# A change to a kernel

A Trainium2 kernel in Tile for eight cores. Each change is traced through the code before it is run; then its result is given, and at the end why.

## The inputs

From the reference program:

~~~python
kernel_name = 'mk_adaln_d1_jaxref_r4_cea15e'
~~~

The reference program's inputs, by name, type and shape, before any split over the cores:

~~~text
L0_attn_x: bfloat16 [4, 1024, 256]
L0_attn_wq: bfloat16 [256, 256]
L0_attn_wk: bfloat16 [256, 256]
L0_attn_wv: bfloat16 [256, 256]
L0_attn_wo: bfloat16 [256, 256]
L0_ffn_router_w: bfloat16 [256, 8]
L0_ffn_router_b: bfloat16 [8]
L0_ffn_w1: bfloat16 [8, 256, 1024]
L0_ffn_b1: bfloat16 [8, 1024]
L0_ffn_w2: bfloat16 [8, 1024, 256]
L0_ffn_b2: bfloat16 [8, 256]
L0_c: bfloat16 [4, 256]
L0_wmod: bfloat16 [256, 1536]
~~~

## The kernel

This version passes the check below. Parts that the changes do not touch are left out, as marked.

~~~python
import contextlib
from concourse import bass, mybir
from concourse.libnrt import PhysicalAddress
from concourse.replica_groups import logical_to_physical_core_id
from concourse.kernels.custom_comms.operand import get_peer_info
BF = mybir.dt.bfloat16
F32 = mybir.dt.float32
ALU = mybir.AluOpType
ACT = mybir.ActivationFunctionType
AX = mybir.AxisListType
PSUM = bass.MemoryType.PSUM
ENGS = [mybir.EngineType.PE, mybir.EngineType.Activation, mybir.EngineType.DVE, mybir.EngineType.Pool,
        mybir.EngineType.SP]
POOL = [mybir.EngineType.Pool]
GROUP = [list(range(8))]
BIG = 128.0
NT = 8
NO = 4
NH = 8
E = 8
KSEL = 512
ROUNDS = 5
CAP = 96
NRES = 4
def input_shard_spec():
    return {
        "L0_attn_x": (("core_a", "core_b"), None, None),
        "L0_c": (("core_a", "core_b"), None),
        "L0_attn_wq": ("hbm", None),
        "L0_attn_wk": ("hbm", None),
        "L0_attn_wv": ("hbm", None),
    }
def _peer(arm, r):
    phys = logical_to_physical_core_id(arm.logical - arm.logical % 8 + r, arm.node_id_4)
    return PhysicalAddress.from_phys(phys, node_id=arm.node_id_4)
def _ndma(info):
    return bin(info.peer_dma_mask).count("1")
def kernel(tc, ins, outs):
# ... lines 39 to 44 left out
    with contextlib.ExitStack() as st:
        cst = st.enter_context(tc.tile_pool(name="cst", bufs=1))
        wk_ = st.enter_context(tc.tile_pool(name="wk", bufs=2))
        ast = st.enter_context(contextlib.ExitStack())
        atp = ast.enter_context(tc.tile_pool(name="atp", bufs=1))
        wa_ = ast.enter_context(tc.tile_pool(name="wa", bufs=3))
        ep = ast.enter_context(tc.tile_pool(name="ep", bufs=4))
        psA = ast.enter_context(tc.tile_pool(name="psA", bufs=2, space=PSUM))
        def pst():
            return psA.tile([128, 512], F32, name="pt_", tag="t")
        def pstb():
            return psA.tile([128, 1024], BF, name="ptb_", tag="t")
        def psS():
            return psA.tile([128, 2, 512], F32, name="pS", tag="S")
        x_sb = atp.tile([128, NT, 256], BF, name="x_sb", tag="Tx_sb")
        xv = x[0].rearrange("(t p) d -> p t d", p=128)
        wmod = atp.tile([128, 2, 1536], BF, name="wmod")
        cT = atp.tile([128, 2], BF, name="cT")
        wqkv = atp.tile([128, 3, 256], BF, name="wqkv")
        wo = atp.tile([128, 2, 256], BF, name="wo")
        rw = cst.tile([128, 2, 8], BF, name="rw")
        rb = cst.tile([128, 8], BF, name="rb")
        b1n = atp.tile([64, 128], BF, name="b1n")
        b2n = cst.tile([16, 256], BF, name="b2n")
        b2g = cst.tile([16, 2, 256], BF, name="b2g")
        x_own = atp.tile([128, NO, 256], BF, name="x_own")
        wmv = ins["L0_wmod"][:, :].rearrange("(k p) n -> p k n", p=128)
        a.dma_start(out=cT[:], in_=ins["L0_c"][0].rearrange("(k p) -> p k", p=128))
        sy.dma_start(out=wmod[:, :, 0:512], in_=wmv[:, :, 0:512])
        a.dma_start(out=x_sb[:, 0:4, :], in_=xv[:, 0:4, :])
        for i, n in enumerate(("L0_attn_wq", "L0_attn_wk", "L0_attn_wv")):
# ... lines 76 to 90 left out
        w1 = [cst.tile([128, 2, 1024], BF, name=f"w1{e}") for e in range(NRES)]
        w2 = [cst.tile([128, 8, 256], BF, name=f"w2{e}") for e in range(NRES)]
        for e in range(NRES):
            sy.dma_start(out=w1[e][:], in_=ins["L0_ffn_w1"][e].rearrange("(k p) f -> p k f", p=128))
            sy.dma_start(out=w2[e][:], in_=ins["L0_ffn_w2"][e].rearrange("(t p) h -> p t h", p=128))
        def asel(ap, pattern, op, fill, base, cm):
            g.affine_select(out=ap, in_=ap, pattern=pattern, compare_op=op, fill=fill, base=base, channel_multiplier=cm)
        ident = cst.tile([128, 128], BF, name="ident")
        g.memset(ident[:], 0.0)
        asel(ident[:], [[-1, 128]], ALU.not_equal, 1.0, 0, 1)
        eps = cst.tile([128, NT], F32, name="eps")
        v.memset(eps[:], -0.5)
        parc = cst.tile([128, 1], F32, name="parc")
        v.tensor_copy(parc[:], eps[:, bass.ds(par_v, 1)])
        nbig = cst.tile([128, 1], F32, name="nbig")
        v.memset(nbig[:], -BIG)
        zrow = atp.tile([1, 272], BF, name="zrow")
        v.memset(zrow[:], 0.0)
        ones = cst.tile([128, 512], BF, name="ones")
        v.memset(ones[:], 1.0)
        tri = atp.tile([128, 128], BF, name="tri")
        hm = atp.tile([128, NH], BF, name="hm")
        hm2 = atp.tile([128, 4], BF, name="hm2")
        kg = atp.tile([128, 2, 128], BF, name="kg")
        rk = atp.tile([128, 2, 128], BF, name="rk")
        a0g = atp.tile([128, 2, 128], BF, name="a0g")
        hmf = atp.tile([128, NH], F32, name="hmf")
        selM = atp.tile([128, 4, 128], BF, name="selM")
        krow = atp.tile([128, 1], F32, name="krow")
        stri = cst.tile([128, 128], BF, name="stri")
        penF = atp.tile([128, 128], BF, name="penF")
        penD = atp.tile([128, 128], BF, name="penD")
        penN = atp.tile([128, 128], BF, name="penN")
        iota1 = cst.tile([128, 128], BF, name="iota1")
        zsq = atp.tile([128, 128], BF, name="zsq")
        rank = cst.tile([1, 1], mybir.dt.int32, name="rank")
        zidx = atp.tile([128, 128], F32, name="zidx")
        iota16 = cst.tile([128, 16], F32, name="iota16")
        vx = atp.tile([128, NT, NH, 17], BF, name="vx")
        sels = {n: atp.tile([128, 4, 128], BF, name=f"sel{n}") for n in "VKQN"}
# ... lines 131 to 162 left out
        big = cst.tile([128, NO, 8, 256], BF, name="big")
        KT = atp.tile([128, 4, 1024], BF, name="KT", tag="TKT")
        QT = atp.tile([128, 4, 1024], BF, name="QT")
# ... lines 166 to 168 left out
        stt = atp.tile([128, NT, 6], F32, name="stt")
        mv = atp.tile([128, NT, 2], F32, name="mv")
        rstd = atp.tile([128, NT], F32, name="rstd")
        xT = atp.tile([128, 2, 1024], BF, name="xT", tag="TxT")
        def turn(hf):
            pt = psA.tile([128, 2, 1024], BF, name="pT", tag="S")
            for k in range(2):
                for t in range(4):
                    pe.transpose(pt[:, k, t * 128:(t + 1) * 128], x_sb[:, hf * 4 + t, k * 128:(k + 1) * 128], ident[:])
                if k and hf == 0:
                    v.tensor_copy(xT[:, k, 0:512], pt[:, k, 0:512])
                else:
                    a.activation(xT[:, k, hf * 512:(hf + 1) * 512], pt[:, k, 0:512], ACT.Copy)
        def stats(hf):
            tl = range(hf * 4, hf * 4 + 4)
            sl = slice(hf * 4, hf * 4 + 4)
            for t in tl:
                v.bn_stats(stt[:, t, :], x_sb[:, t, :])
                v.bn_aggr(mv[:, t, :], stt[:, t, :])
            v.tensor_scalar(rstd[:, sl], mv[:, sl, 1], 1e-5, None, op0=ALU.add)
            g.tensor_tensor(rstd[:, sl], rstd[:, sl], eps[:, sl], op=ALU.pow)
        modT = atp.tile([128, 10], F32, name="modT")
        sc1 = atp.tile([128, 2], F32, name="sc1")
        scb = atp.tile([128, 2], BF, name="scb")
# ... lines 193 to 196 left out
        def mod_cols(lo, hi):
            p = pst()
            for m in range(lo, hi):
                for k in range(2):
                    pe.matmul(p[:, m:m + 1], wmod[:, k, m * 128:(m + 1) * 128], scb[:, k:k + 1],
                              start=(k == 0), stop=(k == 1))
            v.tensor_copy(modT[:, lo:hi], p[:, lo:hi])
# ... lines 204 to 206 left out
        wT = atp.tile([128, 2, 384], BF, name="wT")
        wf = atp.tile([128, 2, 384], F32, name="wf", tag="Twf")
        wh = atp.tile([128, 2, 2, 384], BF, name="wh", tag="Twh")
        c2b = atp.tile([128, 384], F32, name="c2b")
        mh = atp.tile([128, 4], BF, name="mh")
        ml = atp.tile([128, 4], BF, name="ml")
        for i in range(3):
# ... lines 214 to 216 left out
            a.activation(wT[:, :, i * 128:(i + 1) * 128], pw[:, 0:256].rearrange("p (k n) -> p k n", k=2),
                         ACT.Copy, scale=0.25 if i == 0 else 1.0)
        def mod_rows(w, scale):
            c = slice(2 * w, 2 * w + 2)
            v.tensor_scalar(mh[:, c], modT[:, c], scale, None, op0=ALU.mult)
            v.scalar_tensor_tensor(ml[:, c], modT[:, c], scale, mh[:, c], op0=ALU.mult, op1=ALU.subtract)
            p = pst()
            for k in range(2):
                for hl in range(2):
                    pe.matmul(p[:, 0:384], (mh, ml)[hl][:, 2 * w + k:2 * w + k + 1].broadcast_to([128, 128]), wT[:, k, :],
                              start=(k + hl == 0), stop=(k + hl == 2))
            return p
# ... lines 229 to 236 left out
        sp = atp.tile([128, NT, 256], BF, name="sp")
        sgk = atp.tile([128, NT, 128], BF, name="sgk")
        mkp = atp.tile([128, NT, 24, 16], BF, name="mkp")
        kT = atp.tile([128, 1024], BF, name="kT")
        qT = atp.tile([128, 1024], BF, name="qT")
        skT = atp.tile([128, 1024], BF, name="skT")
        sqT = atp.tile([128, 1024], BF, name="sqT")
        oq = atp.tile([128, 1024], BF, name="oq")
        pmx = atp.tile([128, 1024], BF, name="pmx")
        pmn = atp.tile([128, 1024], BF, name="pmn")
        qm = atp.tile([128, 1024], BF, name="qm", tag="Tqm")
        ZQ = atp.tile([128, 2, 1024], BF, name="ZQ")
        tot0 = atp.tile([128, 2, 1], F32, name="tot0")
        ends_ = atp.tile([128, 2, 2, 4], F32, name="ends")
        over_ = atp.tile([128, 2, 4], BF, name="over")
        flg = atp.tile([1, 65], mybir.dt.int32, name="flg")
        wz = atp.tile([128, NT, NH], F32, name="wz")
        a0m = atp.tile([128, NH, 128], BF, name="a0m", tag="Ta0m")
        kTm = atp.tile([128, NH, 128], BF, name="kTm", tag="TkTm")
        def project(t):
# ... lines 257 to 261 left out
            mx = wa_.tile([128, 24], F32, name="mx")
            aj = wa_.tile([128, 24, 16], F32, name="aj")
            cj = wa_.tile([128, 24, 16], F32, name="cj")
# ... lines 265 to 273 left out
        def features(hf):
# ... lines 275 to 285 left out
            q1 = wa_.tile([128, 512], BF, name="q1", bufs=1)
            q2 = wa_.tile([128, 512], BF, name="q2", bufs=1)
# ... lines 288 to 291 left out
        def keys(hf, b2):
            s_ = slice(hf * 512, hf * 512 + 512)
            p2 = psS() if hf == 0 else None
            for b in (2 * b2, 2 * b2 + 1):
                p = p2[:, b % 2, :] if hf == 0 else pst()[:]
                pe.matmul(p, sels["V"][:, b, :], kT[:, s_], start=True, stop=False)
                pe.matmul(p, sels["K"][:, b, :], skT[:, s_], start=False, stop=True)
                if hf == 1:
                    a.activation(KT[:, b, s_], p, ACT.Identity, bias=krow[:, 0:1])
            if hf == 0:
                a.activation(KT[:, 2 * b2:2 * b2 + 2, s_], p2[:], ACT.Identity, bias=krow[:, 0:1])
        def queries(hf, b2):
            s_ = slice(hf * 512, hf * 512 + 512)
            p2 = psS() if hf == 0 else None
            for b in (2 * b2, 2 * b2 + 1):
                p = p2[:, b % 2, :] if hf == 0 else pst()[:]
                pe.matmul(p, sels["V"][:, b, :], qT[:, s_], start=True, stop=False)
                pe.matmul(p, sels["Q"][:, b, :], sqT[:, s_], start=False, stop=False)
                pe.matmul(p, selM[:, b, :], qm[:, s_], start=False, stop=True)
                if b % 2:
                    v.tensor_copy(QT[:, b, s_], p)
                else:
                    a.activation(QT[:, b, s_], p, ACT.Copy)
        def counts(hf):
# ... lines 316 to 319 left out
            for w in range(2):
                cn = pst()
                for t in range(4):
                    T = hf * 4 + t
# ... lines 324 to 327 left out
                t1 = wa_.tile([128, 512], BF, name=f"t{w}", bufs=1)
                fac = (oq, sqT)[w][:, s_]
                if hf == 0:
                    v.tensor_copy(tot0[:, w, :], cn[:, 511:512])
                    v.tensor_tensor(t1[:], cn[:], fac, op=ALU.mult)
                    if w == 0:
                        a0 = wa_.tile([128, 128], F32, name="a0")
# ... lines 335 to 348 left out
            if hf == 0:
                ok = wa_.tile([128, 128], BF, name="ok")
# ... lines 351 to 379 left out
        def zero_weights(hf):
            p = pst()
            for t in range(4):
                T = hf * 4 + t
                pe.matmul(p[:, t * 8:t * 8 + 8], qm[:, T * 128:(T + 1) * 128], hm[:], start=True, stop=True)
            a.activation(wz[:, hf * 4:hf * 4 + 4, :].rearrange("p t h -> p (t h)"), p[:, 0:32], ACT.Exp, scale=-1.0)
# ... lines 386 to 389 left out
        def pv_fence(hf, T2, first):
            if first:
                pvs[hf, T2] = psA.tile([128, 2, NH, 17], F32, name="pv", tag="v")
            pe.matmul(pvs[hf, T2][:].rearrange("p t h d -> p (t h d)"), zrow[:, 0:128], zrow[:, 0:272], start=first, stop=not first)
        def pv_warm(hf):
            pe.matmul(pvs[hf, 0][:].rearrange("p t h d -> p (t h d)"), zsq[:], kT[:, 0:272], start=False, stop=False)
        def pv_add(hf, T, h, lhs, rhs):
            pe.matmul(pvs[hf, T % 4 // 2][:, T % 2, h, :], lhs, rhs, start=False, stop=False)
        def scores(unit, b):
# ... lines 399 to 409 left out
            et = ep.tile([128, 2, 512], BF, name="et")
            a.activation(et[:, :, 0:n], pS[:, :, 0:n], ACT.Exp, bias=nbig[:, 0:1])
            return et
        def values(hf, unit, b, et):
            for s in range(2):
                c = 0
                for (kb, q0, w) in unit:
                    for i in range(w // 128):
                        pv_add(hf, q0 // 128 + i, 2 * b + s, et[:, s, c + i * 128:c + i * 128 + 128], vx[:, kb, 2 * b + s, :])
                    c += w
        pvc = atp.tile([128, NT, NH, 17], F32, name="pvc")
        def collect(hf):
            for T2 in range(2):
                T_ = slice(hf * 4 + T2 * 2, hf * 4 + T2 * 2 + 2)
                pv_fence(hf, T2, False)
                if hf == 0:
                    v.tensor_copy(pvc[:, T_], pvs[hf, T2][:])
                else:
                    v.tensor_tensor(pvc[:, T_], pvs[hf, T2][:], tzs[:, T_], op=ALU.add)
        def negatives():
            f1 = atp.tile([128, NH, 128], BF, name="f1", tag="Twf")
            mn = atp.tile([128, NH, 128], BF, name="mn", tag="Twh")
            qn = atp.tile([128, 4, 128], BF, name="qn")
            en = atp.tile([128, NH, 128], BF, name="en", tag="Tx_sb")
# ... lines 434 to 471 left out
        att = atp.tile([128, 2, NO, 128], BF, name="att")
        tzs = atp.tile([128, NT, NH, 17], F32, name="tzs", tag="TxT")
        own = atp.tile([128, NO, 128], BF, name="own")
        rcv = atp.tile([128, NO, 128], BF, name="rcv")
        def zeros(Ts):
            zs = {}
            def add(T):
                p = pst()
                for h in range(NH):
                    pe.matmul(p[:, h * 17:h * 17 + 17], zs[T, h // 4][:, h % 4, :], vx[:, 0, h, :], start=True, stop=True)
                v.tensor_tensor(tzs[:, T], p[:, 0:136].rearrange("p (h d) -> p h d", h=NH),
                                wz[:, T, :].unsqueeze(2).broadcast_to([128, NH, 17]), op=ALU.mult)
            for T in Ts:
                c_ = slice(T * 128, T * 128 + 128)
                for gr in range(2):
# ... lines 487 to 490 left out
                    z = wa_.tile([128, 4, 128], BF, name="zs", bufs=4)
# ... lines 492 to 503 left out
        def finish(hf):
            for T2 in range(2):
                s2 = slice(hf * 4 + T2 * 2, hf * 4 + T2 * 2 + 2)
                rec = wa_.tile([128, 2, NH], F32, name="rec")
                v.reciprocal(rec[:], pvc[:, s2, :, 16])
                v.tensor_tensor(att[:, :, hf * 2 + T2, :].rearrange("p t (h d) -> p t h d", d=16), pvc[:, s2, :, 0:16],
                                rec[:].unsqueeze(3).broadcast_to([128, 2, NH, 16]), op=ALU.mult)
        def slow():
            some = nc.values_load(flg[0:1, 64:65], engines=ENGS, min_val=0, max_val=64 * 128)
            sc = atp.tile([128, 2, 1024], F32, name="sc", tag="TKT")
            so, sw = sc[:, 0, :], sc[:, 1, :]
            rel = atp.tile([128, 1024], mybir.dt.int16, name="rel", tag="Ta0m")
            pr = atp.tile([128, 1024], BF, name="pr", tag="TkTm")
            prT = atp.tile([128, 1024], BF, name="prT", tag="Tqm")
            t128 = atp.tile([128, NT], F32, name="t128")
            m8 = atp.tile([128, 8], F32, name="m8")
            nm = atp.tile([128, 1], F32, name="nm")
            qh = atp.tile([128, 128], BF, name="qh")
# ... lines 522 to 526 left out
            with tc.If(some > 0, preferred_fallthrough_block=False):
                with tc.For_i(0, NT, 1) as T:
                    with tc.For_i(0, NH, 1) as h:
                        f = nc.values_load(flg[0:1, bass.ds(T * NH + h, 1)], engines=ENGS, min_val=0, max_val=128)
                        with tc.If(f > 0):
                            v.tensor_scalar(qh[:], qT[:, bass.ds(T * 128, 128)], hmf[:, bass.ds(h, 1)], None, op0=ALU.mult)
                            v.tensor_scalar(so, rel[:], t128[:, bass.ds(T, 1)], -1e30, op0=ALU.is_gt, op1=ALU.mult)
                            for c0 in (0, 512):
                                p = pst()
                                pe.matmul(p[:], qh[:], kT[:, c0:c0 + 512], start=True, stop=True)
                                v.tensor_tensor(so[:, c0:c0 + 512], so[:, c0:c0 + 512], p[:], op=ALU.add)
                            for r in range(8):
                                src = so if r == 0 else sw
                                v.max(out=m8[:], in_=src)
                                v.match_replace(out=sw, in_to_replace=m8[:], in_values=src, imm_value=-3e38)
                                if r == 0:
                                    v.tensor_scalar(nm[:], m8[:, 0:1], -1.0, None, op0=ALU.mult)
                            a.activation(pr[:], so, ACT.Exp, bias=nm[:, 0:1])
                            v.scalar_tensor_tensor(pr[:], sw, -2e38, pr[:], op0=ALU.is_lt, op1=ALU.mult)
                            p = pstb()
                            for kb in range(NT):
                                pe.transpose(p[:, kb * 128:kb * 128 + 128], pr[:, kb * 128:kb * 128 + 128], ident[:])
                            v.tensor_copy(prT[:], p[:])
                            p = pst()
                            for kb in range(NT):
                                pe.matmul(p[:, 0:17], prT[:, kb * 128:kb * 128 + 128], vx[:, kb, bass.ds(h, 1), :].squeeze(1),
# ... lines 553 to 555 left out
        def drain(gen):
            for _ in gen:
                pass
        gbb = cst.tile([128, 256], F32, name="gbb")
        cbb = cst.tile([128, 2, 256], BF, name="cbb")
        b1T = cst.tile([128, 64], F32, name="b1T")
        woT = atp.tile([128, 2, 256], BF, name="woT")
        gsg = atp.tile([128, 4], F32, name="gsg")
        wog = atp.tile([128, 2, 256], BF, name="wog")
        t8 = atp.tile([128, 2, 2, 8], F32, name="t8")
        t8b = atp.tile([128, 2, 2, 2, 8], BF, name="t8b")
        wr = atp.tile([128, 2, 2, 8], BF, name="wr")
        wrf = atp.tile([128, 2, 8], F32, name="wrf")
        rmean = atp.tile([128, 8], F32, name="rmean")
        c2r = atp.tile([128, 8], F32, name="c2r")
        def later_rows():
            v.tensor_scalar(zsq[:], KT[:, 0, 0:128], 0.0, None, op0=ALU.mult)
            mod_cols(4, 10)
            v.scalar_tensor_tensor(rank[:], zsq[0:1, 0:1], 0.0, iota1[0:1, bass.ds(pid_v, 1)], op0=ALU.mult, op1=ALU.add)
            yield
            v.tensor_scalar(modT[:, 8:10], modT[:, 8:10], 1.0, None, op0=ALU.add)
            for j, c in ((0, 8), (1, 6)):
                for k in range(2):
                    v.tensor_scalar(t8[:, j, k, :], rw[:, k, :], modT[:, c + k:c + k + 1], None, op0=ALU.mult)
            v.tensor_copy(t8b[:, 0], t8[:])
            v.tensor_tensor(t8b[:, 1], t8[:], t8b[:, 0], op=ALU.subtract)
            yield
            p = pst()
            for j in range(2):
                for k in range(2):
# ... lines 586 to 588 left out
            v.tensor_tensor(c2r[:], p[:, 8:16], rb[:], op=ALU.add)
            v.tensor_tensor(wrf[:], t8[:, 0], rmean[:].unsqueeze(1).broadcast_to([128, 2, 8]), op=ALU.subtract)
            v.tensor_copy(wr[:, 0], wrf[:])
            v.tensor_tensor(wr[:, 1], wrf[:], wr[:, 0], op=ALU.subtract)
            yield
            v.tensor_scalar(gsg[:, 0:2], modT[:, 4:6], 0.0, 2.0, op0=ALU.is_ge, op1=ALU.mult)
            v.scalar_tensor_tensor(gsg[:, 2:4], modT[:, 4:6], -1.0, modT[:, 4:6], op0=ALU.mult, op1=ALU.max)
            v.tensor_scalar(gsg[:, 2:4], gsg[:, 2:4], 0.25, None, op0=ALU.max)
            v.scalar_tensor_tensor(modT[:, 4:6], gsg[:, 0:2], -1.0, gsg[:, 2:4], op0=ALU.add, op1=ALU.mult)
            p = pstb()
            pe.transpose(p[:, 0:64], b1n[:], ident[0:64, 0:64])
            v.tensor_copy(b1T[:], p[:, 0:64])
            for t in range(2):
                v.tensor_scalar(wog[:, t, :], wo[:, t, :], modT[:, 4 + t:5 + t], None, op0=ALU.mult)
            yield
            p = pstb()
            for ks in range(2):
                for t in range(2):
                    pe.transpose(p[:, (ks * 2 + t) * 128:(ks * 2 + t + 1) * 128], wog[:, t, ks * 128:(ks + 1) * 128], ident[:])
            v.tensor_copy(woT[:].rearrange("p s n -> p (s n)"), p[:, 0:512])
            yield
        def turns(*gens):
            gens = list(gens)
            while gens:
                for gn in list(gens):
                    try:
                        next(gn)
                        yield
                    except StopIteration:
                        gens.remove(gn)
        done = []
        def of_zeros():
            yield from zeros(range(4))
            while 0 not in done:
                yield
            v.tensor_tensor(pvc[:, 0:4], pvc[:, 0:4], tzs[:, 0:4], op=ALU.add)
            finish(0)
            while 1 not in done:
                yield
            yield from zeros(range(4, NT))
        def of_keys(neg):
            yield from neg
            done.append(0)
            yield from overflows(0)
        def of_counts(rows):
            yield from counts(1)
            zero_weights(1)
            done.append(1)
            yield
            for o in range(NO):
                g.tensor_copy(big[:, o], qm[:, 1023:1024].unsqueeze(2).broadcast_to([128, 8, 256]))
            yield from rows
            yield from overflows(1)
# ... lines 642 to 700 left out
        x1 = cst.tile([128, NO, 256], F32, name="x1")
        h2 = cst.tile([128, NO, 256], BF, name="h2")
        scs = cst.tile([128, NO, E], F32, name="scs")
        st2 = atp.tile([128, NO, 6], F32, name="st2")
        mv2 = atp.tile([128, NO, 2], F32, name="mv2")
        rs2 = atp.tile([128, NO], F32, name="rs2")
        lg = atp.tile([128, NO, E], F32, name="lg")
        red = atp.tile([128, NO], F32, name="red")
        a2i = atp.tile([128, E, NO], F32, name="a2i")
        a2o = cst.tile([128, 8, NO], F32, name="a2o")
        with tc.collective(replica_groups=GROUP, shared_outs=[rcv[:]], sems=1, stream="x") as cc:
            for arm in tc.SwitchCoreId(POOL):
# ... lines 713 to 717 left out
                cc.wait_inc(cc.sems[0], _ndma(info), acquire=[rcv[:]])
        v.tensor_copy(own[:], att[:, bass.ds(par_v, 1)].squeeze(1))
        aT = atp.tile([128, 2, NO, 128], BF, name="aT")
        for ks, src in enumerate((own, rcv)):
            p = pstb()
            for o in range(NO):
                pe.transpose(p[:, o * 128:o * 128 + 128], src[:, o, :], ident[:])
            if ks == 0:
                a.activation(aT[:, ks].rearrange("p n i -> p (n i)"), p[:, 0:512], ACT.Copy)
            else:
                a.activation(aT[:, ks, 0:2].rearrange("p n i -> p (n i)"), p[:, 0:256], ACT.Copy)
                v.tensor_copy(aT[:, ks, 2:4].rearrange("p n i -> p (n i)"), p[:, 256:512])
        x1bs = []
        pws = []
        for hf in range(2):
            p = psS()[:, 0, :]
            for n in range(2):
                pe.matmul(p[:, n * 256:(n + 1) * 256], aT[:, 0, hf * 2 + n, :], woT[:, 0, :], start=True, stop=False)
                pe.matmul(p[:, n * 256:(n + 1) * 256], aT[:, 1, hf * 2 + n, :], woT[:, 1, :], start=False, stop=True)
            pws.append(p)
        for hf in range(2):
            o2 = slice(hf * 2, hf * 2 + 2)
            v.tensor_tensor(x1[:, o2, :], pws[hf].rearrange("p (n c) -> p n c", n=2), x_own[:, o2, :], op=ALU.add)
            x1b = wa_.tile([128, 2, 256], BF, name="x1b", bufs=2)
            a.activation(x1b[:], x1[:, o2, :], ACT.Copy)
            x1bs.append(x1b)
        for o in range(NO):
            v.bn_stats(st2[:, o, :], x1[:, o, :])
        for o in range(NO):
            v.bn_aggr(mv2[:, o, :], st2[:, o, :])
        v.tensor_scalar(rs2[:], mv2[:, :, 1], 1e-5, None, op0=ALU.add)
        g.tensor_tensor(rs2[:], rs2[:], eps[:, 0:NO], op=ALU.pow)
        pr_ = pst()
        for hf in range(2):
            p = psA.tile([128, 2, 1024], BF, name="pT", tag="S")[:, 0, :]
            for n in range(2):
                for k in range(2):
                    pe.transpose(p[:, (k * 2 + n) * 128:(k * 2 + n + 1) * 128], x1bs[hf][:, n, k * 128:(k + 1) * 128], ident[:])
            hT = wa_.tile([128, 2, 256], BF, name="hT", bufs=2)
            a.activation(hT[:].rearrange("p k n -> p (k n)"), p[:, 0:512], ACT.Copy)
            for n in range(2):
                o = hf * 2 + n
                for k in range(2):
                    for hl in range(2):
                        pe.matmul(pr_[:, o * 8:o * 8 + 8], hT[:, k, n * 128:(n + 1) * 128], wr[:, hl, k, :], start=(k + hl == 0), stop=(k + hl == 2))
        bc = lambda t: t.unsqueeze(2).broadcast_to([128, NO, E])
        v.tensor_tensor(lg[:], pr_[:, 0:32].rearrange("p (o e) -> p o e", o=NO), bc(rs2[:]), op=ALU.mult)
        v.tensor_tensor(lg[:], lg[:], c2r[:].unsqueeze(1).broadcast_to([128, NO, E]), op=ALU.add)
        v.tensor_reduce(red[:], lg[:], axis=AX.X, op=ALU.max)
        v.tensor_tensor(lg[:], lg[:], bc(red[:]), op=ALU.subtract)
        a.activation(lg[:], lg[:], ACT.Exp)
        v.tensor_reduce(red[:], lg[:], axis=AX.X, op=ALU.add)
        v.reciprocal(red[:], red[:])
        v.tensor_tensor(a2i[:].rearrange("p e o -> p o e"), lg[:], bc(red[:]), op=ALU.mult)
        v.tensor_copy(scs[:], a2i[:].rearrange("p e o -> p o e"))
        with tc.collective(replica_groups=GROUP, shared_outs=[a2o[:]], sems=1, stream="a2a") as cc:
            inc = cc.remote_dma_broadcast_einops(a2o[:], a2i[:], remote_sem=cc.sems[0], rearrange="R p S f -> S p R f")
            cc.wait_inc(cc.sems[0], inc, acquire=[a2o[:]])
        lo_ = cst.tile([128, 1], F32, name="lo_")
        v.tensor_scalar(lo_[:], rs2[:, 0:1], 0.0, None, op0=ALU.mult)
        sv = a2o[:].rearrange("p r f -> p (r f)")
        w = 1.0
        for r in range(ROUNDS):
            w /= 16.0
            th = wk_.tile([128, 16], F32, name="th")
            cm = wk_.tile([128, 16, 32], BF, name="cm")
            ct = wk_.tile([128, 16], BF, name="ct")
            nn = wk_.tile([128, 1], F32, name="nn")
            v.tensor_scalar(th[:], iota16[:], w, lo_[:, 0:1], op0=ALU.mult, op1=ALU.add)
            v.tensor_tensor(cm[:], sv.unsqueeze(1).broadcast_to([128, 16, 32]),
                            th[:].unsqueeze(2).broadcast_to([128, 16, 32]), op=ALU.is_ge)
            with nc.allow_low_precision("counts up to 32 are exact in bf16"):
                v.tensor_reduce(ct[:], cm[:], axis=AX.X, op=ALU.add)
            p = pst()
            pe.matmul(p[:, 0:16], ones[:, 0:128], ct[:], start=True, stop=True)
            v.tensor_scalar(th[:], p[:, 0:16], KSEL - 0.5, 0.0, op0=ALU.is_ge, op1=ALU.add, accum_out=nn[:])
            v.scalar_tensor_tensor(lo_[:], nn[:], w, lo_[:], op0=ALU.mult, op1=ALU.add)
        scl = atp.tile([128, 2], BF, name="scl")
        rsl = atp.tile([128, NO], F32, name="rsl")
        v.scalar_tensor_tensor(scl[:], a2o[:, 0, 0:2], 0.0, scb[:], op0=ALU.mult, op1=ALU.add)
        v.scalar_tensor_tensor(rsl[:], a2o[:, 0, :], 0.0, rs2[:], op0=ALU.mult, op1=ALU.add)
        for part in (3, 4, 5):
            p = psS()[:, 0, :]
            for k in range(2):
                pe.matmul(p[:, 0:256], scl[:, k:k + 1].broadcast_to([128, 128]), wmod[:, k, part * 256:(part + 1) * 256], start=(k == 0), stop=(k == 1))
            if part == 3:
                v.tensor_copy(cbb[:, 0, :], p[:, 0:256])
            elif part == 4:
                v.tensor_scalar(cbb[:, 1, :], p[:, 0:256], 1.0, None, op0=ALU.add)
            else:
                gb1 = wa_.tile([128, 256], F32, name="gb1", bufs=1)
                v.tensor_scalar(gb1[:], p[:, 0:256], 0.0, 2.0, op0=ALU.is_ge, op1=ALU.mult)
                v.tensor_scalar(gbb[:], p[:, 0:256], -1.0, None, op0=ALU.mult)
                v.tensor_tensor(gbb[:], gbb[:], p[:, 0:256], op=ALU.max)
                v.tensor_scalar(gbb[:], gbb[:], 0.25, None, op0=ALU.max)
                v.scalar_tensor_tensor(gbb[:], gb1[:], -1.0, gbb[:], op0=ALU.add, op1=ALU.mult)
        for hf in range(2):
            o2 = slice(hf * 2, hf * 2 + 2)
            xh = wa_.tile([128, 2, 256], BF, name="xh", bufs=1)
            for n in range(2):
                o = hf * 2 + n
                v.tensor_scalar(xh[:, n, :], x1[:, o, :], mv2[:, o, 0:1], rsl[:, o:o + 1], op0=ALU.subtract, op1=ALU.mult)
            g.tensor_tensor(xh[:], xh[:], cbb[:, 1, :].unsqueeze(1).broadcast_to([128, 2, 256]), op=ALU.mult)
            g.tensor_tensor(h2[:, o2, :], xh[:], cbb[:, 0, :].unsqueeze(1).broadcast_to([128, 2, 256]), op=ALU.add)
        ast.close()
        late = st.enter_context(tc.tile_pool(name="late", bufs=1, reuse_waits="tile"))
        for e in range(NRES, E):
            w1.append(late.tile([128, 2, 1024], BF, name=f"w1{e}"))
            w2.append(late.tile([128, 8, 256], BF, name=f"w2{e}"))
            sy.dma_start(out=w1[e][:], in_=ins["L0_ffn_w1"][e].rearrange("(k p) f -> p k f", p=128))
            sy.dma_start(out=w2[e][:], in_=ins["L0_ffn_w2"][e].rearrange("(t p) h -> p t h", p=128))
        msel = late.tile([128, 8, NO], F32, name="msel")
        msk = late.tile([128, E, NO], F32, name="msk")
        slot = late.tile([128, NO, E], F32, name="slot")
        gmb = late.tile([128, NO, E], BF, name="gmb")
        gT = late.tile([16, 2, 128], BF, name="gT")
        with tc.tile_pool(name="ps1", bufs=4, space=PSUM, reuse_waits="tile") as ps:
            hi_ = late.tile([128, 1], F32, name="hi_")
            abv = late.tile([128, 32], BF, name="abv")
            abn = late.tile([128, 1], F32, name="abn")
            abb = late.tile([128, 1], BF, name="abb")
            eq = late.tile([128, 32], BF, name="eq")
            eqs = late.tile([128, 32], BF, name="eqs")
            cum = late.tile([128, 33], BF, name="cum")
            need = late.tile([128, 1], F32, name="need")
            v.tensor_scalar(hi_[:], lo_[:], w, None, op0=ALU.add)
            v.tensor_scalar(abv[:], sv, hi_[:, 0:1], 0.0, op0=ALU.is_ge, op1=ALU.add, accum_out=abn[:])
            v.tensor_scalar(eq[:], sv, lo_[:, 0:1], None, op0=ALU.is_ge)
            v.tensor_copy(abb[:], abn[:])
            wps = ps.tile([128, 512], F32, name="wps", tag="w", bufs=1)
            def warm_on(t, n):
                for _ in range(n):
                    pe.matmul(wps[:, 0:256], ones[:, 0:128], t.unsqueeze(1).broadcast_to([128, 8, 32]), start=True, stop=True)
            warm_on(eq[:], 2)
            perm = lambda t: t.rearrange("p (b s o) -> p b o s", b=4, s=2)
            nat = lambda t: t.rearrange("p (b o s) -> p b o s", b=4, s=2)
            v.tensor_tensor(nat(eqs[:]), perm(eq[:]), perm(abv[:]), op=ALU.subtract)
            v.memset(cum[:, 0:1], 0.0)
            v.tensor_tensor_scan(cum[:, 1:33], eqs[:], eqs[:], 0.0, op0=ALU.add, op1=ALU.bypass)
            p = ps.tile([128, 512], F32, name="pc", tag="t")
# ... lines 858 to 864 left out
            with tc.collective(replica_groups=GROUP, shared_outs=[msk[:]], sems=1, stream="msk") as cc:
                inc = cc.remote_dma_broadcast_einops(msk[:], msel[:], remote_sem=cc.sems[0], rearrange="R p S f -> S p R f")
                cc.wait_inc(cc.sems[0], inc, acquire=[msk[:]])
            b2m = late.tile([16, 2], F32, name="b2m")
            v.tensor_reduce(b2m[:], ident[0:16, 0:16].rearrange("p (t e) -> p t e", t=2), axis=AX.X, op=ALU.add)
            for t2 in range(2):
                v.scalar_tensor_tensor(b2g[:, t2, :], b2n[:], b2m[:, t2:t2 + 1], gbb[0:16, :], op0=ALU.mult, op1=ALU.mult)
            mskb = late.tile([128, NO, E], BF, name="mskb")
            car = late.tile([128, NO, E], BF, name="car")
            v.tensor_copy(mskb[:], msk[:].rearrange("p e o -> p o e"))
# ... lines 875 to 878 left out
            p = ps.tile([128, 512], F32, name="pc", tag="t")
# ... lines 880 to 884 left out
            p = ps.tile([128, 1024], BF, name="pg", tag="t")
            for t2 in range(2):
                pe.transpose(p[0:16, t2 * 128:(t2 + 1) * 128], gmb[:, t2 * 2:t2 * 2 + 2, :].rearrange("p o e -> p (o e)"), ident[:])
            a.activation(gT[:].rearrange("p o i -> p (o i)"), p[0:16, 0:256], ACT.Copy)
            warm_on(car[:].rearrange("p o e -> p (o e)"), 4)
        oh = late.tile([128, NO, E, CAP], BF, name="oh")
        ohg = late.tile([128, NO, E * CAP], BF, name="ohg")
        ohT = late.tile([128, E * CAP // 128, NO, 128], BF, name="ohT")
        iota2 = late.tile([128, CAP], BF, name="iota2")
        g.tensor_copy(iota2[:, 0:CAP - 64], iota1[:, 64:CAP])
        g.tensor_copy(iota2[:, CAP - 64:CAP], iota1[:, 0:64])
        hs = late.tile([128, 2, E, CAP], BF, name="hs")
        eo = late.tile([128, E * CAP // 128, 256], BF, name="eo")
        res = late.tile([128, NO, 256], BF, name="res")
        with (tc.tile_pool(name="psY", bufs=1, space=PSUM, reuse_waits="tile") as psY,
              tc.tile_pool(name="psF", bufs=6, space=PSUM, reuse_waits="tile") as psF,
              tc.tile_pool(name="fp", bufs=3) as fp):
            py = psY.tile([128, 2, 2, 256], F32, name="py")
            def gather(e0, n):
                en = slice(e0, e0 + n)
                for o in range(NO):
                    for e in range(e0, e0 + n):
                        v.tensor_scalar(oh[:, o, e, :], iota1[:, 0:CAP], slot[:, o, e:e + 1], None, op0=ALU.is_equal)
                for k in range(2):
                    p = psF.tile([128, 512], F32, name="ph", tag="t")
                    for o in range(NO):
                        pe.matmul(p[:, 0:n * CAP], h2[:, o, k * 128:(k + 1) * 128],
                                  oh[:, o, en, :].rearrange("p e s -> p (e s)"), start=(o == 0), stop=(o == NO - 1))
                    if n == 4 or k == 0:
                        a.activation(hs[:, k, en, :].rearrange("p e s -> p (e s)"), p[:, 0:n * CAP], ACT.Copy)
                    else:
                        v.tensor_copy(hs[:, k, en, :].rearrange("p e s -> p (e s)"), p[:, 0:n * CAP])
            def gated(e):
                for o in range(NO):
                    g.tensor_scalar(ohg[:, o, e * CAP:(e + 1) * CAP], (iota1, iota2)[e % 2][:, 0:CAP], slot[:, o, e:e + 1],
                                    scs[:, o, e:e + 1], op0=ALU.is_equal, op1=ALU.mult)
            def turned(j):
                p = psF.tile([128, 1024], BF, name="pot", tag="t")
                for o in range(NO):
                    pe.transpose(p[:, o * 128:(o + 1) * 128], ohg[:, o, j * 128:(j + 1) * 128], ident[:])
                a.activation(ohT[:, j].rearrange("p o i -> p (o i)"), p[:, 0:512], ACT.Copy)
            def scatter(j):
                for o in range(NO):
                    pe.matmul(py[:, o // 2, o % 2], ohT[:, j, o, :], eo[:, j, :], start=False,
                              stop=(j == E * CAP // 128 - 1 and o % 2 == 1))
            def expert(e):
                h1 = fp.tile([128, 8, CAP], BF, name="h1")
                for f4 in range(2):
                    p = psF.tile([128, 512], F32, name="pf", tag="t")
                    for fi in range(4):
                        ft = f4 * 4 + fi
                        for k in range(2):
                            pe.matmul(p[:, fi * CAP:(fi + 1) * CAP], w1[e][:, k, ft * 128:(ft + 1) * 128], hs[:, k, e, :],
                                      start=(k == 0), stop=(k == 1))
                    for fi in range(4):
                        ft = f4 * 4 + fi
                        if fi % 2 == 0:
                            a.activation(h1[:, ft, :], p[:, fi * CAP:(fi + 1) * CAP], ACT.Relu,
                                         bias=b1T[:, e * 8 + ft:e * 8 + ft + 1])
                        else:
                            v.tensor_scalar(h1[:, ft, :], p[:, fi * CAP:(fi + 1) * CAP],
                                            b1T[:, e * 8 + ft:e * 8 + ft + 1], 0.0, op0=ALU.add, op1=ALU.max)
                gated(e)
                if e % 4:
                    turned(e // 4 * 3 + e % 4 - 1)
                p = psF.tile([128, 512], F32, name="pe2", tag="t")
                for ft in range(8):
                    pe.matmul(p[0:CAP, 0:256], h1[:, ft, :], w2[e][:, ft, :], start=(ft == 0), stop=(ft == 7))
                at = e * CAP
                for lo, hi in (((0, CAP),) if e % 4 == 0 else ((0, 64), (64, CAP))):
                    d = at + (lo if e % 2 == 0 else (lo + CAP - 64 if lo == 0 else 0))
                    v.tensor_tensor(eo[d % 128:d % 128 + hi - lo, d // 128, :], p[lo:hi, 0:256], gbb[lo:hi, :], op=ALU.mult)
                if e == 0:
                    for t2 in range(2):
                        pe.matmul(py[:, t2].rearrange("p o c -> p (o c)"), gT[:, t2, :], b2g[:].rearrange("p o c -> p (o c)"),
                                  start=True, stop=False)
                for j in late_[e]:
# ... lines 962 to 966 left out
            ovt = late.tile([128, 32], BF, name="ovt")
            ovs = late.tile([128, 1], F32, name="ovs")
            ovb = late.tile([128, 1], BF, name="ovb")
            flx = late.tile([1, 1], mybir.dt.int32, name="flx")
            v.tensor_scalar(ovt[:], oh[:, 3, 3, 0:1].broadcast_to([128, 32]), 0.0, None, op0=ALU.mult)
            v.tensor_tensor(ovt[:], ovt[:], slot[:].rearrange("p o e -> p (o e)"), op=ALU.add)
            v.tensor_scalar(ovt[:], ovt[:], CAP + 0.5, 0.0, op0=ALU.is_gt, op1=ALU.add, accum_out=ovs[:])
            v.tensor_copy(ovb[:], ovs[:])
            p = psF.tile([128, 512], F32, name="pgs", tag="t")
# ... lines 976 to 982 left out
            slx = late.tile([128, NO, E], F32, name="slx")
            y1x = late.tile([128, 256], F32, name="y1x")
            bf_ = big[:].rearrange("p o r c -> p (o r c)")
            cut = lambda lo, a_, b_: bf_[:, lo:lo + a_ * b_].rearrange("p (a b) -> p a b", a=a_)
            w1x, w2x, ohx, hsx = cut(0, 2, 1024), cut(2048, 8, 256), cut(4096, NO, CAP), cut(4608, 2, CAP)
            h1x, eox, ohTx = cut(5120, 8, CAP), bf_[:, 6144:6400], cut(6400, NO, 128)
            v.tensor_copy(slx[:], slot[:])
# ... lines 990 to 992 left out
            with tc.If(extra > 0, preferred_fallthrough_block=False):
                with tc.For_i(1, -(-512 // CAP), 1) as _:
                    v.tensor_scalar(slx[:], slx[:], -float(CAP), None, op0=ALU.add)
                    with tc.For_i(0, E, 1) as ex:
# ... lines 997 to 1000 left out
                        for k in range(2):
                            p = psF.tile([128, 512], F32, name="ph", tag="t")
                            for o in range(NO):
                                pe.matmul(p[:, 0:CAP], h2[:, o, k * 128:(k + 1) * 128], ohx[:, o], start=(o == 0), stop=(o == NO - 1))
                            a.activation(hsx[:, k], p[:, 0:CAP], ACT.Copy)
                        for ft in range(8):
                            p = psF.tile([128, 512], F32, name="pf", tag="t")
                            for k in range(2):
                                pe.matmul(p[:, 0:CAP], w1x[:, k, ft * 128:(ft + 1) * 128], hsx[:, k], start=(k == 0), stop=(k == 1))
                            a.activation(h1x[:, ft], p[:, 0:CAP], ACT.Relu, bias=b1T[:, bass.ds(ex * 8 + ft, 1)])
                        p = psF.tile([128, 512], F32, name="pe2", tag="t")
                        for ft in range(8):
                            pe.matmul(p[0:CAP, 0:256], h1x[:, ft], w2x[:, ft], start=(ft == 0), stop=(ft == 7))
                        a.activation(eox[0:CAP], p[0:CAP, 0:256], ACT.Copy)
                        p = psF.tile([128, 1024], BF, name="pot", tag="t")
                        for o in range(NO):
                            pe.transpose(p[0:CAP, o * 128:(o + 1) * 128], ohx[:, o], ident[:])
                        v.tensor_copy(ohTx[0:CAP].rearrange("p o i -> p (o i)"), p[0:CAP, 0:512])
                        for o in range(NO):
                            p = psF.tile([128, 512], F32, name="pyx", tag="t")
                            pe.matmul(p[:, 0:256], ohTx[0:CAP, o], eox[0:CAP], start=True, stop=True)
                            v.tensor_tensor(y1x[:], p[:, 0:256], gbb[:], op=ALU.mult)
                            v.scalar_tensor_tensor(x1[:, o, :], y1x[:], scs[:, o, bass.ds(ex, 1)], x1[:, o, :], op0=ALU.mult, op1=ALU.add)
            for o in range(NO):
                v.tensor_tensor(res[:, o, :], py[:, o // 2, o % 2], x1[:, o, :], op=ALU.add)
        ov = out[:, :, :].rearrange("b (o s p) d -> o p b s d", s=2, p=128)
        for o in range(NO):
            with tc.collective(replica_groups=GROUP, shared_outs=[big[:, o]], sems=1, stream=f"out{o}") as cc:
                for arm in tc.SwitchCoreId(POOL):
                    me = arm.logical % 8
                    if me == 0:
                        cc.wait_entry_barrier(synchronizes=[big[:, o]])
                        tot_ = sum(_ndma(get_peer_info(_peer(arm, r), arm.pa)) for r in range(1, 8))
                        cc.wait_inc(cc.sems[0], tot_, acquire=[big[:, o]])
                    else:
                        dst = _peer(arm, 0)
                        info = get_peer_info(arm.pa, dst)
# ... lines 1038 to 1047 left out
~~~

## The check

Each version is built for the chip and then run in the instruction-level simulator with its race detector on. The run must end, and the outputs must be finite and agree with the reference within bounds. A version can fail by a data race, a semaphore race, a deadlock, NaN or inf, wrong values, a read of memory that it has not written, or a refusal by the build. The simulator fills memory that was never written with NaN and refuses most reads of bytes that still belong to an earlier tile. Tile gives a tile its slot at its first write; tiles of one tag take their slots in the order in which the code first writes them, while other ready work may be reordered; a deadlock over slots is found when the kernel is built. The race detector takes semaphore waits and drains, with what follows from them, as order. Queue order serves between TensorE's matmuls and transposes, except in the row-tile case below; on another engine it does not order a compute instruction's write after an earlier compute instruction's read, whatever the distance. It also counts as data races, when nothing orders them, two engines on one PSUM bank and 32-partition quadrant, reads included; two matmuls from different row tiles of one tiling mode into one bank and quadrant; and two Pool instructions in which different Q7 cores both read or both write the same 16 partitions, the cores being counted from each operand's start partition. A wait on an engine's compute instruction covers its earlier compute instructions. Most reads of SBUF or PSUM bytes last written under another tensor's name are refused, padding included.

## Change 1, to the kernel above

~~~diff
--- before.py
+++ after.py
@@ -20,6 +20,7 @@
 E = 8
 KSEL = 512
 ROUNDS = 5
+TDVE = 12
 CAP = 96
 NRES = 4
 def input_shard_spec():
@@ -557,7 +558,8 @@
             for _ in gen:
                 pass
         gbb = cst.tile([128, 256], F32, name="gbb")
-        cbb = cst.tile([128, 2, 256], BF, name="cbb")
+        ln2 = cst.tile([128, 4], F32, name="ln2")
+        b2m = cst.tile([16, 2], F32, name="b2m")
         b1T = cst.tile([128, 64], F32, name="b1T")
         woT = atp.tile([128, 2, 256], BF, name="woT")
         gsg = atp.tile([128, 4], F32, name="gsg")
@@ -574,6 +576,7 @@
             v.scalar_tensor_tensor(rank[:], zsq[0:1, 0:1], 0.0, iota1[0:1, bass.ds(pid_v, 1)], op0=ALU.mult, op1=ALU.add)
             yield
             v.tensor_scalar(modT[:, 8:10], modT[:, 8:10], 1.0, None, op0=ALU.add)
+            v.tensor_copy(ln2[:], modT[:, 6:10])
             for j, c in ((0, 8), (1, 6)):
                 for k in range(2):
                     v.tensor_scalar(t8[:, j, k, :], rw[:, k, :], modT[:, c + k:c + k + 1], None, op0=ALU.mult)
@@ -727,6 +730,21 @@
             else:
                 a.activation(aT[:, ks, 0:2].rearrange("p n i -> p (n i)"), p[:, 0:256], ACT.Copy)
                 v.tensor_copy(aT[:, ks, 2:4].rearrange("p n i -> p (n i)"), p[:, 256:512])
+        scl = atp.tile([128, 2], BF, name="scl")
+        gb1 = wa_.tile([128, 256], F32, name="gb1", bufs=1)
+        v.scalar_tensor_tensor(scl[:], own[:, 0, 0:2], 0.0, scb[:], op0=ALU.mult, op1=ALU.add)
+        p = pst()
+        for k in range(2):
+            pe.matmul(p[:, 0:256], scl[:, k:k + 1].broadcast_to([128, 128]), wmod[:, k, 1280:1536], start=(k == 0), stop=(k == 1))
+        v.tensor_scalar(gb1[:], p[:, 0:256], 0.0, 2.0, op0=ALU.is_ge, op1=ALU.mult)
+        v.tensor_scalar(gbb[:], p[:, 0:256], -1.0, None, op0=ALU.mult)
+        v.tensor_tensor(gbb[:], gbb[:], p[:, 0:256], op=ALU.max)
+        v.tensor_scalar(gbb[:], gbb[:], 0.25, None, op0=ALU.max)
+        v.scalar_tensor_tensor(gbb[:], gb1[:], -1.0, gbb[:], op0=ALU.add, op1=ALU.mult)
+        v.tensor_reduce(b2m[:], ident[0:16, 0:16].rearrange("p (t e) -> p t e", t=2), axis=AX.X, op=ALU.add)
+        for t2 in range(2):
+            g.tensor_scalar(b2g[:, t2, :], gbb[0:16, :], b2m[:, t2:t2 + 1], None, op0=ALU.mult)
+            g.tensor_tensor(b2g[:, t2, :], b2g[:, t2, :], b2n[:], op=ALU.mult)
         x1bs = []
         pws = []
         for hf in range(2):
@@ -784,41 +802,23 @@
             ct = wk_.tile([128, 16], BF, name="ct")
             nn = wk_.tile([128, 1], F32, name="nn")
             v.tensor_scalar(th[:], iota16[:], w, lo_[:, 0:1], op0=ALU.mult, op1=ALU.add)
-            v.tensor_tensor(cm[:], sv.unsqueeze(1).broadcast_to([128, 16, 32]),
-                            th[:].unsqueeze(2).broadcast_to([128, 16, 32]), op=ALU.is_ge)
             with nc.allow_low_precision("counts up to 32 are exact in bf16"):
-                v.tensor_reduce(ct[:], cm[:], axis=AX.X, op=ALU.add)
+                for en, t0, t1 in ((g, TDVE, 16), (v, 0, TDVE)):
+                    if t0 == t1:
+                        continue
+                    en.tensor_tensor(cm[:, t0:t1], sv.unsqueeze(1).broadcast_to([128, t1 - t0, 32]),
+                                     th[:, t0:t1].unsqueeze(2).broadcast_to([128, t1 - t0, 32]), op=ALU.is_ge)
+                    en.tensor_reduce(ct[:, t0:t1], cm[:, t0:t1], axis=AX.X, op=ALU.add)
             p = pst()
             pe.matmul(p[:, 0:16], ones[:, 0:128], ct[:], start=True, stop=True)
             v.tensor_scalar(th[:], p[:, 0:16], KSEL - 0.5, 0.0, op0=ALU.is_ge, op1=ALU.add, accum_out=nn[:])
             v.scalar_tensor_tensor(lo_[:], nn[:], w, lo_[:], op0=ALU.mult, op1=ALU.add)
-        scl = atp.tile([128, 2], BF, name="scl")
         rsl = atp.tile([128, NO], F32, name="rsl")
-        v.scalar_tensor_tensor(scl[:], a2o[:, 0, 0:2], 0.0, scb[:], op0=ALU.mult, op1=ALU.add)
+        nmr = atp.tile([128, NO], F32, name="nmr")
         v.scalar_tensor_tensor(rsl[:], a2o[:, 0, :], 0.0, rs2[:], op0=ALU.mult, op1=ALU.add)
-        for part in (3, 4, 5):
-            p = psS()[:, 0, :]
-            for k in range(2):
-                pe.matmul(p[:, 0:256], scl[:, k:k + 1].broadcast_to([128, 128]), wmod[:, k, part * 256:(part + 1) * 256], start=(k == 0), stop=(k == 1))
-            if part == 3:
-                v.tensor_copy(cbb[:, 0, :], p[:, 0:256])
-            elif part == 4:
-                v.tensor_scalar(cbb[:, 1, :], p[:, 0:256], 1.0, None, op0=ALU.add)
-            else:
-                gb1 = wa_.tile([128, 256], F32, name="gb1", bufs=1)
-                v.tensor_scalar(gb1[:], p[:, 0:256], 0.0, 2.0, op0=ALU.is_ge, op1=ALU.mult)
-                v.tensor_scalar(gbb[:], p[:, 0:256], -1.0, None, op0=ALU.mult)
-                v.tensor_tensor(gbb[:], gbb[:], p[:, 0:256], op=ALU.max)
-                v.tensor_scalar(gbb[:], gbb[:], 0.25, None, op0=ALU.max)
-                v.scalar_tensor_tensor(gbb[:], gb1[:], -1.0, gbb[:], op0=ALU.add, op1=ALU.mult)
-        for hf in range(2):
-            o2 = slice(hf * 2, hf * 2 + 2)
-            xh = wa_.tile([128, 2, 256], BF, name="xh", bufs=1)
-            for n in range(2):
-                o = hf * 2 + n
-                v.tensor_scalar(xh[:, n, :], x1[:, o, :], mv2[:, o, 0:1], rsl[:, o:o + 1], op0=ALU.subtract, op1=ALU.mult)
-            g.tensor_tensor(xh[:], xh[:], cbb[:, 1, :].unsqueeze(1).broadcast_to([128, 2, 256]), op=ALU.mult)
-            g.tensor_tensor(h2[:, o2, :], xh[:], cbb[:, 0, :].unsqueeze(1).broadcast_to([128, 2, 256]), op=ALU.add)
+        v.scalar_tensor_tensor(nmr[:], mv2[:, :, 0], -1.0, rsl[:], op0=ALU.mult, op1=ALU.mult)
+        for o in range(NO):
+            a.activation(h2[:, o, :], x1[:, o, :], ACT.Identity, bias=nmr[:, o:o + 1], scale=rsl[:, o:o + 1])
         ast.close()
         late = st.enter_context(tc.tile_pool(name="late", bufs=1, reuse_waits="tile"))
         for e in range(NRES, E):
@@ -865,10 +865,6 @@
             with tc.collective(replica_groups=GROUP, shared_outs=[msk[:]], sems=1, stream="msk") as cc:
                 inc = cc.remote_dma_broadcast_einops(msk[:], msel[:], remote_sem=cc.sems[0], rearrange="R p S f -> S p R f")
                 cc.wait_inc(cc.sems[0], inc, acquire=[msk[:]])
-            b2m = late.tile([16, 2], F32, name="b2m")
-            v.tensor_reduce(b2m[:], ident[0:16, 0:16].rearrange("p (t e) -> p t e", t=2), axis=AX.X, op=ALU.add)
-            for t2 in range(2):
-                v.scalar_tensor_tensor(b2g[:, t2, :], b2n[:], b2m[:, t2:t2 + 1], gbb[0:16, :], op0=ALU.mult, op1=ALU.mult)
             mskb = late.tile([128, NO, E], BF, name="mskb")
             car = late.tile([128, NO, E], BF, name="car")
             v.tensor_copy(mskb[:], msk[:].rearrange("p e o -> p o e"))
@@ -911,9 +907,11 @@
                         pe.matmul(p[:, 0:n * CAP], h2[:, o, k * 128:(k + 1) * 128],
                                   oh[:, o, en, :].rearrange("p e s -> p (e s)"), start=(o == 0), stop=(o == NO - 1))
                     if n == 4 or k == 0:
-                        a.activation(hs[:, k, en, :].rearrange("p e s -> p (e s)"), p[:, 0:n * CAP], ACT.Copy)
+                        a.activation(hs[:, k, en, :].rearrange("p e s -> p (e s)"), p[:, 0:n * CAP], ACT.Identity,
+                                     bias=ln2[:, k:k + 1], scale=ln2[:, 2 + k:3 + k])
                     else:
-                        v.tensor_copy(hs[:, k, en, :].rearrange("p e s -> p (e s)"), p[:, 0:n * CAP])
+                        v.tensor_scalar(hs[:, k, en, :].rearrange("p e s -> p (e s)"), p[:, 0:n * CAP],
+                                        ln2[:, 2 + k:3 + k], ln2[:, k:k + 1], op0=ALU.mult, op1=ALU.add)
             def gated(e):
                 for o in range(NO):
                     g.tensor_scalar(ohg[:, o, e * CAP:(e + 1) * CAP], (iota1, iota2)[e % 2][:, 0:CAP], slot[:, o, e:e + 1],
@@ -1002,7 +1000,7 @@
                             p = psF.tile([128, 512], F32, name="ph", tag="t")
                             for o in range(NO):
                                 pe.matmul(p[:, 0:CAP], h2[:, o, k * 128:(k + 1) * 128], ohx[:, o], start=(o == 0), stop=(o == NO - 1))
-                            a.activation(hsx[:, k], p[:, 0:CAP], ACT.Copy)
+                            a.activation(hsx[:, k], p[:, 0:CAP], ACT.Identity, bias=ln2[:, k:k + 1], scale=ln2[:, 2 + k:3 + k])
                         for ft in range(8):
                             p = psF.tile([128, 512], F32, name="pf", tag="t")
                             for k in range(2):
~~~

### Trace

1. The hunks, in order.
 - `TDVE = 12` is a constant.
 - `cbb` leaves `cst`; `ln2` [128,4] F32 and `b2m` [16,2] F32 enter it.
 - `later_rows` copies `modT[:, 6:10]` into `ln2`.
 - After the `aT` loop come `scl`, `gb1`, a `pst()` bank (tag "t"), the `gbb` chain, `b2m`, and `b2g` on Pool.
 - The threshold rounds split `cm`/`ct` at column 12 between Pool and VectorE.
 - The block for parts 3, 4, 5 and the `xh` loop go; `nmr` and four ScalarE activations write `h2`.
 - The late `b2m`/`b2g` block goes.
 - `gather` and the overflow loop apply `ln2` while evacuating PSUM.

2. Does `ln2` hold the right numbers? `mod_cols` puts wmod columns m*128..m*128+127 into `modT[:, m]`. Old part 3 was wmod columns 768..1023, so m = 6, 7: the shift. Old part 4 was 1024..1279, so m = 8, 9: the scale, with 1.0 added. The copy follows `v.tensor_scalar(modT[:, 8:10], modT[:, 8:10], 1.0, ...)`, so `ln2[:, 0:2]` is the shift and `ln2[:, 2:4]` is 1+scale. Later printed lines alter only `modT[:, 4:6]`. Partition p of column k is channel k*128+p, which is the row order of `hs[:, k]`. The indices `k:k+1` and `2+k:3+k` match.

3. Does the affine commute with the gather? The old `h2` was xhat*(1+scale)+shift, and the one-hot sum picked one row. Now the matmul picks xhat and the affine follows: for a filled slot, p*(1+scale)+shift is the same value. For an empty slot p is 0; `hs` was 0 and becomes shift. That changes `h1` and `eo` for that slot. Does it reach the output? `scatter` multiplies by `ohT`, the transpose of `ohg`, whose column for an empty slot is 0 in every token. A finite `eo` times 0 adds 0. In the overflow loop `ohTx`, transposed from `ohx`, does the same, provided the unseen `ohx` lines keep the one-hot form. The affine needs at most one token per slot, which is also what the expert's Relu needs. The values agree up to rounding.

4. Is the new `h2` equal to (x1-mean)*rstd? `nmr` = mean*(-1)*rsl, and the activation computes rsl*x1+nmr. The Trainium skill on ScalarE gives out = func(scale*in + bias), with scale and bias as per-partition [128,1] operands and a single rounding. `nmr[:, o:o+1]` and `rsl[:, o:o+1]` are F32 [128,1]. `mv2[:, :, 0]` is a strided [128,4] view, matching `rsl`. `rsl` still comes from `a2o[:, 0, :]*0 + rs2`. `nmr` and `rsl` are written on VectorE and read on ScalarE, both through tiles, so Tile places the waits. `h2` is right.

5. The early gate. `scl` = own*0 + scb; `own` is written by `v.tensor_copy(own[:], ...)` just above and is finite attention output. `wmod[:, k, 1280:1536]` is old part 5 (5*256 = 1280). `wmod` has no shared tag, so it lives until `ast.close()`; the DMA for these columns is not printed, but the removed block read the same bytes from the same tile. The matmul pair uses start on k = 0 and stop on k = 1 over p[:, 0:256], a 1 KiB stretch of one bank. Each VectorE line reads PSUM as one tensor input at most: `v.tensor_tensor(gbb[:], gbb[:], p[:, 0:256], ...)` has only p there. Sign and clamp lines are the old ones, so `gbb` is unchanged.

6. Can the extra `pst()` block? Tag "t" has 2 slots. First writes run: own's `pstb`, rcv's `pstb`, the new p, `pr_`, then the rounds. The new p waits for own's ScalarE copy; `pr_` waits for rcv's two copies; round 0 waits for the `gbb` readers of the new p. Each release depends only on work earlier in the code. Banks remain t 2, S 4, v 2, eight in all. No cycle appears.

7. `b2g`. `b2m` reduces `ident[0:16, 0:16]` viewed as (t e): row 0 gives (1,0), row 15 gives (0,1). Pool then does `b2g` = gbb*b2m and b2g*b2n in place. All operands are SBUF, start at partition 0 and cover 16 partitions, so Q7 core 0 handles both instructions; the in-place pass touches the same elements. The tile dependency covers read after write, and `expert(0)`'s matmul waits on the Pool write. The intermediate is bf16: one more rounding of the gate, about 0.2 to 0.4 percent on a bias term. That is small beside the other bf16 steps.

8. The split rounds. Round 0, w = 1/16: `th` [128,16] on VectorE; Pool writes `cm[:, 12:16]` and `ct[:, 12:16]` (bytes 24..31), VectorE `cm[:, 0:12]` and `ct[:, 0:12]` (bytes 0..23). Shapes are [128,4,32] and [128,12,32], with `sv` and `th` broadcast to each. The neighbouring writes are disjoint, and the counting matmul reads all 16 columns, so it must wait on both engines. Does `v.tensor_scalar(th[:], p...)` overwrite `th` while Pool reads it? It reads p, which follows the matmul, which follows Pool's `ct`; Pool's earlier comparison is covered. Round 2 reuses round 0's slots with bufs=2 after those readers. Round 4 is alike.

9. Is Pool allowed these instructions? Every operand lies in SBUF and the reduction is along the free axis. The Trainium skill on GPSIMD describes `TENSOR_TENSOR` there and a Pool `tensor_reduce` on the partition axis; for a free-axis reduction it names VectorE's `tensor_reduce` and does not say whether Pool accepts one. Comparisons already run on Pool in `gated` (`is_equal`). The bf16 sums lie inside `allow_low_precision`, and 32 is exact in bf16. Pool reads of `a2o` follow `cc.wait_inc(..., acquire=[a2o[:]])`. A builder limit on the reduction remains a small residue.

10. Removed waits. `scl` no longer hangs on `a2o`; nothing printed uses that delay for correctness. `h2` still hangs on it through `rsl`. Late tiles over `atp` bytes must wait for the ScalarE reads of `nmr` and `rsl`, which release tracking with `reuse_waits="tile"` covers. The names `en`, `t0`, `t1` are kernel-level locals; `gather` assigns its own `en`. `w` keeps its value for `hi_`. No printed line still reads `cbb`. Space falls: `cbb` and `xh` go, and the new tiles are a few bytes.

11. Gather evacuation: the `v.tensor_scalar` has one PSUM tensor and two F32 pointer scalars of one dtype; the ScalarE form is as in step 4. `ln2` is in `cst`, written in `later_rows` long before.

12. Forecast: no fault is met on any traced path. The riskiest access is the Pool/VectorE sharing of `cm`, `ct` and `th`, closed by the disjoint columns and by the matmul that reads all of `ct`. Pool's free-axis reduction and the extra gate rounding are the remaining doubts.

Verdict before the run: it passes the check (chance of passing: 82 in 100).

### Result

The version was refused by the build.

~~~text
AssertionError: tensor_tensor on nc.gpsimd: is_ge with in0 dt.float32, in1 dt.float32 and out dt.bfloat16 has no Pool-engine datapath: with a floating-point out the Pool engine runs only pow, or add, subtract and mult on floating-point inputs (neuron-cc: NCC_IBIR766 "the Pool engine only supports pow/add/subtract/mult for float TensorTensor", or NCC_IXCG966 / NCC_IXCG083 when in0 is a 32- or 64-bit integer); use nc.vector.tensor_tensor
~~~

## Trying a fix

The message refuses a Pool `tensor_tensor` with `is_ge`, both inputs float32 and a bfloat16 output. It is the first pass of `for en, t0, t1 in ((g, TDVE, 16), (v, 0, TDVE))`: `sv` and `th` are F32, `cm` is BF, and `en` is `g`. With a floating-point output, Pool's two-tensor form has only pow, add, subtract and mult. The change set this off by moving columns 12 to 15 to Pool; the precedent in `gated` is `g.tensor_scalar`, another instruction. A repair that keeps the comparison on Pool can supply the same 0/1 values through that form. Each column of `th` is one value per partition, so it serves as a pointer scalar over `sv`, four times a round. No printed line of the kernel reduces on Pool, so the reduction returns to VectorE. The new `b2g` lines use only mult.

~~~diff
--- before.py
+++ after.py
@@ -804,10 +804,9 @@
             v.tensor_scalar(th[:], iota16[:], w, lo_[:, 0:1], op0=ALU.mult, op1=ALU.add)
             with nc.allow_low_precision("counts up to 32 are exact in bf16"):
-                for en, t0, t1 in ((g, TDVE, 16), (v, 0, TDVE)):
-                    if t0 == t1:
-                        continue
-                    en.tensor_tensor(cm[:, t0:t1], sv.unsqueeze(1).broadcast_to([128, t1 - t0, 32]),
-                                     th[:, t0:t1].unsqueeze(2).broadcast_to([128, t1 - t0, 32]), op=ALU.is_ge)
-                    en.tensor_reduce(ct[:, t0:t1], cm[:, t0:t1], axis=AX.X, op=ALU.add)
+                for t0 in range(TDVE, 16):
+                    g.tensor_scalar(cm[:, t0, :], sv, th[:, t0:t0 + 1], None, op0=ALU.is_ge)
+                v.tensor_tensor(cm[:, 0:TDVE], sv.unsqueeze(1).broadcast_to([128, TDVE, 32]),
+                                th[:, 0:TDVE].unsqueeze(2).broadcast_to([128, TDVE, 32]), op=ALU.is_ge)
+                v.tensor_reduce(ct[:], cm[:], axis=AX.X, op=ALU.add)
             p = pst()
             pe.matmul(p[:, 0:16], ones[:, 0:128], ct[:], start=True, stop=True)
~~~

Pool now compares in the instruction form that `gated` already builds, and VectorE reduces all 16 columns after both engines have written `cm`. Columns 0 to 11 and 12 to 15 are disjoint, and the overwrite of `th` comes after the reduction and the counting matmul. No tile grows. The remaining risks are a builder limit on `is_ge` in Pool's scalar form, and a fault elsewhere in the change that this refusal hid. Chance of passing: 81 in 100.

The patched version passed the check.

The run confirms that the build accepts `is_ge` in Pool's scalar form with F32 inputs and a BF output, and that the values hold; the patched version was not run on a chip. The patch cures the fault for the check. It gives up Pool's share of the reduction, which no run tested alone. "No printed line of the kernel reduces on Pool" fits only the version before the change: `en.tensor_reduce` with `en = g` did. Setting `TDVE` to 16 would make the loop skip the Pool pass and so also avoid the refused call, but it takes back the split.

## Why change 1 failed

The deciding rule is the builder's own, as the message gives it: what Pool may compute depends on the instruction form as well as on the operation. Before the change the same comparison was issued as `v.tensor_tensor`, outside that Pool limit. The build stopped at the comparison, so whether it would have accepted the Pool `tensor_reduce` on the next line is not shown by either run.

On a chip. The build refuses this version, so no program exists and nothing reaches a chip.

The trace in hindsight. Step 9 went wrong. It reached the right instruction but closed it with "Comparisons already run on Pool in `gated` (`is_equal`)". Legality of an ALU op in one instruction form was assumed to carry to the other. The patched version shows that the precedent holds for the form it comes from. The step also leaned on the Trainium skill's `TENSOR_TENSOR` on GPSIMD, where the worked example is an add, not a comparison.

The printed code gave a hint: Pool's other `tensor_tensor` calls use pow and mult (also add, in the `h2` line the change removes), while the two-tensor comparison in the kernel before the change is on VectorE. That pattern is no proof; the limit itself is a build rule.

The doubt left at the end of step 9 was put on the reduction, not on the comparison. Step 8 traced the order of a Pool instruction the build would not accept. Step 12's "no fault is met on any traced path" was therefore false, and its "riskiest access" was likewise about ordering rather than legality.

To carry over. When a change moves work from VectorE to Pool, check each op against the exact instruction form: a comparison accepted in `g.tensor_scalar` does not show that `g.tensor_tensor` with a float output accepts one.
